# A change to a kernel

A Trainium2 kernel in raw Bass. Each change is traced through the code before it is run; then its result is given, and at the end why.

## The inputs

The reference program's inputs, by name, type and shape:

~~~text
x: float32 [3125, 256]
src: int32 [53125]
dst: int32 [53125]
edge_attr_3: float32 [53125, 3]
L0_gnn_W: float32 [256, 256]
L0_gnn_a_src: float32 [8, 32]
L0_gnn_a_dst: float32 [8, 32]
L0_gnn_edge_W: float32 [256, 3]
L0_gnn_edge_b: float32 [256]
L0_gnn_bias: float32 [256]
L1_gnn_W1l: float32 [256, 256]
L1_gnn_b1l: float32 [256]
L1_gnn_W1r: float32 [256, 256]
L1_gnn_W2l: float32 [256, 256]
L1_gnn_b2l: float32 [256]
L1_gnn_W2r: float32 [256, 256]
L1_gnn_W3l: float32 [256, 256]
L1_gnn_b3l: float32 [256]
L1_gnn_W3r: float32 [256, 256]
L2_gnn_W: float32 [256, 256]
L2_gnn_b: float32 [256]
L3_gnn_W0: float32 [256, 256]
L3_gnn_al0: float32 [4, 64]
L3_gnn_ar0: float32 [4, 64]
L3_gnn_b0: float32 [256]
L3_gnn_W1: float32 [256, 256]
L3_gnn_al1: float32 [4, 64]
L3_gnn_ar1: float32 [4, 64]
L3_gnn_b1: float32 [256]
~~~

## The kernel

This version passes the check below. Parts that the changes do not touch are left out, as marked.

~~~python
import concourse.bass as bass
from concourse import mybir
from contextlib import ExitStack
F32 = mybir.dt.float32
I32 = mybir.dt.int32
BF16 = mybir.dt.bfloat16
F16 = mybir.dt.float16
ALU = mybir.AluOpType
ACT = mybir.ActivationFunctionType
AX = mybir.AxisListType
N, E, D = 3125, 53125, 256
P = 128
FC = D // P
TILES = -(-E // P)
# ... lines 15 to 17 left out
CW = 4 * P
CHUNKS = [(0, P)] + [(lo, CW) for lo in range(P, NPAD, CW)]
NCH = len(CHUNKS)
ROW_OF = [lo // P for lo, _ in CHUNKS]
ROWS = NPAD // P
WIDE = NPAD + P
BIG = 1.0e30
EPS = 1e-5
TW = D + 16
T = 8
NG = TILES // T
SLOTS = T + 1
LAYERS = [("gat_edge", 8, D + 16), ("sum", 0, D), ("sum", 0, D), ("sum", 0, D), ("sum", 0, D),
          ("gat", 4, D + 8), ("gat", 4, D + 8)]
NL = len(LAYERS)
ATT = [l for l in range(NL) if LAYERS[l][0] != "sum"]
LN_STAGES = [0, 3, 4, 6]
ROOT_STAGES = [0, 1, 2, 3]
MEAN_LAYERS = [1, 2, 3]
DEN_STAGES = [0, 3, 5, 6]
FROM_ACT_STAGES = [3, 4, 5, 6]
LOADS = 20
LOADED = 16 * LOADS
CONSTS = 4 + 3 * 5
SUMS = [l for l in range(NL) if LAYERS[l][0] == "sum"]
STORES = [[0, 0]]
for _c in range(NCH * (NL + 1)):
# ... lines 45 to 52 stand in the diff
SUM_BUFS = 4
PENS = 3 * P + 1
TQ = TILES // 4
PARTS = 3
LANDED_BEFORE = {l: 16 * T * NG // SUM_BUFS * ATT.index(l) for l in ATT}
PACK = 4
PACKS = TILES // PACK
SPAN = 36
KEYS = ROWS * SPAN
CP = 13
NCK = PACKS // CP
CC = CP * SPAN
HQ = 5
NQ = ROWS // HQ
PIECE = HQ * CC // 2
HALVES = ((0, 13), (13, ROWS))
KEY_BUFS = 8
LO_TILES = 16
MORE_STEPS = 11
def is_last(g):
    return isinstance(g, int) and g == NG - 1
def gnn_program(nc, a, out, stop):
    last_stage = NL - 1 if stop is None else stop
    ctx = ExitStack()
    with ctx:
        def sb(name, shape, dt=F32):
            return ctx.enter_context(nc.sbuf_tensor(name, shape, dt))
# ... lines 80 to 97 left out
        ident16 = sb("ident16", [P, P], BF16)
# ... lines 99 to 107 left out
        base = sb("base", [P, NG], I32)
        last = sb("last", [1, NG], I32)
        windows = sb("windows", [1, NG], I32)
# ... lines 111 to 117 left out
        iota16 = sb("iota16", [P, KEYS], F16)
# ... lines 119 to 126 left out
        high_row = high_rows.rearrange("p (h e) -> p h e", h=2)
# ... lines 128 to 183 left out
        u, t = [part[0], part[1]], [part[2], part[3]]
        st = part[3]
        diag = rows[:, 4 * FC * CW:4 * FC * CW + CW]
        scaled_at = 4 * FC * CW + CW + 2 * 4 * D
        scaled = [rows[:, scaled_at + b * FC * CW:scaled_at + (b + 1) * FC * CW].rearrange("p (f n) -> p f n", f=FC) for b in range(2)]
        def tb(w, b):
            at = 4 * FC * CW + CW + b * 4 * w
            return rows[:, at:at + 4 * w].rearrange("p (k w) -> p k w", k=4)
        dst_by_group = rT[0:NG, 0, 0:T * P].bitcast(I32)
        in_tile = rT[0:NG, 0, T * P:T * P + T * P // 2].bitcast(BF16)
        first_of_tile = rT[0:NG, 0, 2 * T * P + 16:2 * T * P + 24].bitcast(I32)
        seg_of_tile = rT[0:TQ, 1, 0:4 * (P + 2)].bitcast(I32).rearrange("p (j w) -> p j w", j=4)
        ends_of_tile = rT[0:TQ, 0, 2 * T * P:2 * T * P + 8].rearrange("p (j k) -> p j k", j=2)
        pens_of_tile = rT[0:TQ, 1, 640:640 + 4 * PENS].rearrange("p (j w) -> p j w", j=4)
        ps = ctx.enter_context(nc.psum_tensor("ps", [P, 8, 512], F32))
        h_ps = ps[:, 0:2, 0:TW]
        enc_ps = ps[:, 4, 0:2 * D].rearrange("p (t d) -> p t d", t=2)
        chunk_ps = [ps[:, 2 * b:2 * b + 2, 0:CC] for b in range(2)]
        adj_ps = [ps[:, 2 * b:2 * b + 2, 0:HALVES[0][1] * SPAN] for b in range(4)]
        more_adj_ps = ps[:, 4:6, 0:HALVES[0][1] * SPAN]
        more_ps = ps[:, 6:8, 0:SPAN]
        alT_ps = ps[0:64, 5, 0:P]
        carry_ps = ps[0:64, 5, P:P + 2]
        edge_ps = ps[0:1, 5, 132:276]
        back_ps = ps[:, 5, 320:384]
        resc_ps = ps[:, 5, 384:384 + FC]
# ... lines 210 to 215 stand in the diff
        gat_den_ps = [ps[0:4, 2 + b, D:D + P] for b in range(2)]
        edge_den_ps = [ps[0:9, 2 + b, D:D + P] for b in range(2)]
        gat_node_ps = [ps[:, 6 + b, 0:D + 4] for b in range(2)]
        edge_node_ps = [ps[:, 6 + b, 0:TW] for b in range(2)]
        tables = {l: nc.dram_tensor(f"table{l}", (NPAD, LAYERS[l][2]), F32, kind="Internal").ap() for l in ATT}
        scores = {l: nc.dram_tensor(f"scores{l}", (NPAD, 4 * PARTS), BF16, kind="Internal").ap() for l in (5, 6)}
        in_tiles = nc.dram_tensor("in_tiles", (NG, T * P), BF16, kind="Internal").ap()
        attr_parts = nc.dram_tensor("attr_parts", (4 * PARTS * PARTS, PAD_E), BF16, kind="Internal").ap()
        w_edge_parts = nc.dram_tensor("w_edge_parts", (PARTS, 4, D), BF16, kind="Internal").ap()
        pen_ends = nc.dram_tensor("pen_ends", (2, TILES), F32, kind="Internal").ap()
        adjacency = nc.dram_tensor("adjacency", (NCK * NQ * P, HQ * CC), F16, kind="Internal").ap()
        inverse_degrees = nc.dram_tensor("inverse_degrees", (1, NPAD), F32, kind="Internal").ap()
        pen_rows = nc.dram_tensor("pen_rows", (TILES, PENS), F32, kind="Internal").ap()
        loaded = sem("loaded")
        consts = sem("consts")
        built = sem("built")
        src_landed = [sem(f"src_landed{b}") for b in range(SUM_BUFS)]
        span_landed = [sem(f"span_landed{q}") for q in range(4)]
        high_landed = [sem("high_landed0"), sem("high_landed1")]
        attr_landed = [sem("attr_landed0"), sem("attr_landed1")]
        edge_turned_ready = sem("edge_turned_ready")
        h_ready = sem("h_ready")
        prod_ready = sem("prod_ready")
        reduced = sem("reduced")
        rows_free = sem("rows_free")
        seg_landed = [sem("seg_landed0"), sem("seg_landed1")]
# ... lines 242 to 244 left out
        turned_hot_ready = sem("turned_hot_ready")
# ... lines 246 to 317 left out
        class Steps:
            def __init__(self, eng, s):
                self.eng, self.s, self.base, self.k, self.i, self.per = eng, s, 0, 0, 0, 0
# ... lines 321 to 330 left out
            def wait(self, at):
                self.eng.wait_ge(self.s, at)
# ... lines 333 to 338 left out
        def wait_alone(eng, s, value):
            eng.wait_ge(s, value)
            eng.sem_inc(passed, 1)
        def pair_loop(eng, step):
            for par in range(2):
                step(par, 0, par)
            with eng.Fori(1, NG // 2 - 1) as i:
                for par in range(2):
                    step(2 * i + par, i, par)
            for par in range(2):
                step(NG - 2 + par, NG // 2 - 1, par)
        class Turns:
            def __init__(self, eng, name):
                self.eng, self.reg = eng, eng.alloc_register(name)
                eng.reg_mov(self.reg, 0)
            def now(self):
                return self.eng.snap(self.reg, min_val=0, max_val=NL * (NG + PACKS + N // P + 1))
            def next(self):
                self.eng.reg_add(self.reg, self.reg, 1)
# ... lines 358 to 362 left out
        def further_windows(eng, count, most, body):
            n = eng.value_load(count, min_val=1, max_val=most)
            with eng.If(n > 1):
                with eng.Fori(1, n) as w:
                    body(w)
            eng.end_ifs()
        def tables_stored(eng, c):
            if c >= 0 and c // NCH in SUMS:
                eng.wait_ge(parts_ready, c - NCH + 1)
            elif c >= 0:
                eng.wait_ge(stored[c % 2], STORES[c + 1][c % 2])
        def layer_done(eng, l):
            if l in ATT:
                eng.wait_ge(added, NG * (ATT.index(l) + 1) + 1)
                eng.wait_ge(windows_done, NG * (ATT.index(l) + 1))
            else:
                eng.wait_ge(layer_added, l)
        def store_tables(sp, s):
            last = s == last_stage
            for i, (lo, n) in enumerate(CHUNKS):
                nk, b = n // P, (NCH * (s + 1) + i) % 2
                sp.wait_ge(row_out, ROWS * (s + 1) + lo // P + nk)
                w = D if last else LAYERS[s + 1][2]
                to = out if last else tables[s + 1]
                sp.dma_start(to[lo:lo + n, :].rearrange("(k p) w -> p k w", p=P), tb(w, b)[:, 0:nk, :]).then_inc(stored[b], 16)
                if not last and s + 1 in scores:
                    sp.wait_ge(split_ready, NCH * (s - 4) + i + 1)
                    sp.dma_start(scores[s + 1][lo:lo + n, :].rearrange("(k p) w -> p k w", p=P),
                                 split[:, b, 0:nk, :]).then_inc(stored[b], 16)
            if last:
                for c in (NCH * (s + 2) - 2, NCH * (s + 2) - 1):
                    tables_stored(sp, c)
        def src_rows(l, par):
            W = LAYERS[l][2]
            at = par * T * TW
            return rows[:, at:at + T * W].rearrange("p (t w) -> p t w", t=T)
        def rows_landed(eng, l, par, h):
            eng.wait_ge(src_landed[par], LANDED_BEFORE[l] + (h + 1) * 16 * T)
# ... lines 401 to 408 stand in the diff
                step(g, g // SUM_BUFS, g % SUM_BUFS)
                if chain:
                    chain.flat()
            for g in range(SUM_BUFS):
                alone(g)
            body = 2 * SUM_BUFS
            with eng.Fori(0, NG // body - 1) as i:
                if chain:
                    chain.enter(i, 2 * per)
                for j in range(body):
                    step(body * i + SUM_BUFS + j, 2 * i + 1 + j // SUM_BUFS, j % SUM_BUFS)
                if chain:
                    chain.leave(NG // body - 1)
# ... lines 422 to 428 stand in the diff
            return j % 2, 2 * h + j // 2
        def edge_pe(pe, l, turns, sum_turns):
            mm = nc.tensor.matmul
            H = 8
            TH = T * H
            HS = H * SLOTS
            pe.wait_ge(row_out, ROWS * (l + 1))
            pe.wait_ge(aside, ASIDE + 16)
            def encode(m, j, h, q):
                par, turn = pair_of(j, h)
                if q == 0:
                    pe.wait_ge(attr_landed[par], 16 * (turn + 1))
                if not (q == 0 and isinstance(m, int) and m == 0):
                    pe.wait_ge(enc_copied, 4 * m + q)
                for i in range(2):
                    k = 2 * q + i
                    ins = mm(enc_ps[:, i, :], attr[:, par, k * P:(k + 1) * P], w_enc[:, :], start=True, stop=True)
                ins.then_inc(enc_ready, 1)
            def spread(m, j, h, q):
                par, turn = pair_of(j, h)
                if q == 0:
                    pe.wait_ge(edge_turned_ready, m + 1)
                pe.wait_ge(span_landed[q], 32 * (m + 1))
                if not (q == 0 and isinstance(m, int) and m == 0):
                    pe.wait_ge(prod_ready, 4 * m + q)
                for i in range(2):
                    k = 2 * q + i
                    ins = mm(ps[:, i, 0:TW], edge_turned[:, par, k, :], spans[:, k, :], start=True, stop=True)
                ins.then_inc(h_ready, 1)
            def turn_scores(n):
                if not (isinstance(n, int) and n == 0):
# ... lines 460 to 462 left out
            def edges(n):
                wait_alone(pe, scans_ready, n + 1)
                for j, ends in ((0, fwd[0:TH + 1, P - 1:P]), (1, bwd[0:TH + 1, 0:1])):
                    ins = mm(edge_ps[:, j * HS:(j + 1) * HS], ends, edge_perm[:, j, :, :].rearrange("p h s -> p (h s)"),
                             start=True, stop=True)
                ins.then_inc(last_ready, 1)
            def carries(n):
                wait_alone(pe, carry_ready, n + 1)
                for j in range(2):
                    ins = mm(carry_ps[0:TH, j:j + 1], carry_th[:, j, 0:TH], one[:, :], start=True, stop=True)
# ... lines 473 to 476 left out
            def rescales(n, b):
                wait_alone(pe, ex_ready, n + 1)
                for f in range(FC):
                    ins = mm(resc_ps[:, f:f + 1], head_of[H][:, f, :], resc_h[b % 2][0:H, :], start=True, stop=True)
                ins.then_inc(resc_ready, 1)
            def sum_tiles(par, b, ks):
                for k in ks:
                    ins = mm(edge_node_ps[par], edge_hot[par][:, k, :], src_rows(l, b)[:, k, 0:TW],
# ... lines 485 to 495 left out
            def turn_sums(g, b):
                par = b % 2
                pe.wait_ge(node_copied, g + 1)
                if not (isinstance(g, int) and g == 0):
# ... lines 500 to 556 left out
        def adjacency_pe(pe):
            mm = nc.tensor.matmul
            pe.wait_ge(row_out, ROWS)
            for j in range(PACKS):
                if j >= 4:
                    pe.wait_ge(adj_copied, 2 * (j - 3))
                for k in range(PACK):
# ... lines 564 to 568 left out
                    for h, (at, end) in enumerate(HALVES):
                        ins = mm(adj_ps[j % 4][:, h, 0:(end - at) * SPAN], lo, hot[:, at * SPAN:end * SPAN],
# ... lines 571 to 573 left out
        def sum_pe(pe, l, turns, sum_turns):
            mm = nc.tensor.matmul
            pe.wait_ge(row_out, ROWS * (l + 1))
            for c in range(NCK):
                if c > 1:
                    pe.wait_ge(window_added, PACKS * (l - 1) + CP * (c - 1))
                for q in range(NQ):
# ... lines 581 to 583 left out
                    for i in range(HQ):
                        t = HQ * q + i
                        for f in range(FC):
                            for k in range(PARTS):
                                ins = mm(chunk_ps[c % 2][:, f, :], xp[k][:, t, f * P:(f + 1) * P], ring[q][:, i, :],
                                         start=t == 0 and k == 0, stop=t == ROWS - 1 and k == PARTS - 1)
                    ins.then_inc(piece_used, 1)
            def window(w):
                pe.wait_ge(more_ready, turns.now() + 1)
                for k in range(PACK):
                    for h, (at, end) in enumerate(HALVES):
                        ins = mm(more_adj_ps[:, h, 0:(end - at) * SPAN], more_lo_hot[:, k, :], more_key_hot[:, k, at * SPAN:end * SPAN],
# ... lines 596 to 599 left out
                for t in range(ROWS):
                    for f in range(FC):
                        for k in range(PARTS):
                            ins = mm(more_ps[:, f, :], xp[k][:, t, f * P:(f + 1) * P], of_tile[:, t, :],
# ... lines 604 to 608 left out
        def gat_pe(pe, l, turns, sum_turns):
            mm = nc.tensor.matmul
            H = 4
            TH = T * H
            ag, gl = NG * ATT.index(l), NG * (l - 5)
            pe.wait_ge(row_out, ROWS * (l + 1))
            def spread_scores(n, j, h):
                par = j % 2
                pe.wait_ge(turned_hot_ready, gl + n + 1)
                pe.wait_ge(near_copied, gl + n + 1)
                for k in range(T):
                    for part in range(PARTS):
                        ins = mm(er_ps[:, k * H:(k + 1) * H], turned_hot[:, par, k, :],
# ... lines 622 to 626 left out
            def edges(n):
                wait_alone(pe, scans_ready, ag + n + 1)
                for j, ends in ((0, fwd[0:TH + 1, P - 1:P]), (1, bwd[0:TH + 1, 0:1])):
                    ins = mm(edge_ps[:, j * H * SLOTS:(j + 1) * H * SLOTS], ends,
                             perm[:, j, :, :].rearrange("p h s -> p (h s)"), start=True, stop=True)
                ins.then_inc(last_ready, 1)
            def carries(n):
                wait_alone(pe, carry_ready, ag + n + 1)
                for j in range(2):
                    ins = mm(carry_ps[0:TH, j:j + 1], carry_th[:, j, 0:TH], one[:, :], start=True, stop=True)
# ... lines 637 to 640 left out
            def rescales(n, par):
                if not (isinstance(n, int) and n == 0):
                    pe.wait_ge(rescaled, ag + n)
                wait_alone(pe, ex_ready, ag + n + 1)
                for f in range(FC):
                    ins = mm(gat_resc_ps[:, f:f + 1], head_of[H][:, f, :], resc_h[par][0:H, :], start=True, stop=True)
                ins.then_inc(resc_ready, 1)
            def sum_tiles(par, b, ks):
                for k in ks:
                    ins = mm(gat_node_ps[par], gat_hot[par][:, k, :], src_rows(l, b)[:, k, 0:D + H],
                             start=k == 0, stop=k == T - 1)
                return ins
            def sums(g, b, half, ks):
                if ks[0] == 0:
                    pe.wait_ge(onehot_ready, ag + g + 1)
                pe.wait_ge(msg_ready, 2 * (ag + g) + half + 1)
                return sum_tiles(b % 2, b, ks)
            def turned(par):
                for f in range(FC):
                    nc.tensor.transpose(gat_ps[par][:, f * P:(f + 1) * P], gat_sums[:, par, f * P:(f + 1) * P], ident[:, :])
                return nc.tensor.transpose(gat_den_ps[par], gat_sums[:, par, D:D + H], ident[:, :])
            def turn_sums(g, b):
                par = b % 2
                pe.wait_ge(node_copied, ag + g + 1)
                pe.wait_ge(windows_done, ag + g - 1)
                turned(par).then_inc(sum_ready, 1)
                def window(w):
                    pe.wait_ge(more_ready, turns.now() + 1)
                    sum_tiles(par, b, range(T)).then_inc(more_nodes, 1)
                    pe.wait_ge(more_copied, sum_turns.now() + 1)
                    turned(par).then_inc(more_summed, 1)
# ... lines 672 to 694 stand in the diff
                if j > 1:
                    pe.wait_ge(near_held, 4 * (l - 5) + j - 1)
                for w in range(4 * PARTS):
                    ins = mm(near_ps[j % 2][:, w // 4, w % 4, :], near_of_tile[:, j, :].rearrange("p (n w) -> p n w", w=4 * PARTS)[:, :, w],
                             ident16[0:TQ, 0:TQ], start=True, stop=True)
                ins.then_inc(near_turned, 1)
            pe.wait_ge(near_held, 4 * (l - 4))
            spread_scores(0, 0, 0)
            turn_scores(0)
            edges(0)
            carries(0)
            turn_back(0)
            spread_scores(1, 1, 0)
            rescales(0, 0)
            gat_loop(pe, step)
        def node_pe(pe, s):
            mm = nc.tensor.matmul
            cb, rb = NCH * (s + 1), ROWS * (s + 1)
            last = s == last_stage
            root = s in ROOT_STAGES and not last
            w = D if last else LAYERS[s + 1][2]
            if s >= 0:
                layer_done(pe, s)
            if s in LN_STAGES:
                lb = NCH * LN_STAGES.index(s)
            def source(i):
# ... lines 721 to 726 left out
            def factors(i):
# ... lines 728 to 732 left out
                elif i > 0:
                    pe.wait_ge(to_act, NCH * FROM_ACT_STAGES.index(s) + i)
                if s == 3:
                    ins = mm(ps[:, 0, 0:n], deg_row[:, :], den[0:9, lo:lo + n], start=True, stop=True)
                else:
                    H = LAYERS[s][1]
                    pe.wait_ge(inv_ready, NCH * ATT.index(s) + i + 1)
                    for f in range(FC):
                        ins = mm(ps[:, f, 0:n], head_of[H][:, f, :], inv[0:H, i % 2, 0:n], start=True, stop=True)
                ins.then_inc(den_bc, 1)
            def mean(i):
                n = CHUNKS[i][1]
                pe.wait_ge(v_ready, lb + i + 1)
                for f in range(FC):
                    ins = mm(ps[:, 3, 0:n], mean_w[:, :], u[i % 2][:, f, 0:n], start=f == 0, stop=f == 1)
                ins.then_inc(mean_ready, 1)
            def variance(i):
# ... lines 750 to 753 left out
                for k in range(n // P):
                    for f in range(FC):
                        ins = mm(ps[:, 2, k:k + 1], t[i % 2][:, f, k * P:(k + 1) * P], mean_w[:, 0:1],
                                 start=f == 0, stop=f == 1)
                ins.then_inc(var_ready, 1)
            def spread_rstd(i):
                n = CHUNKS[i][1]
                pe.wait_ge(diag_ready, lb + i + 1)
                mm(ps[:, 2, 0:n], mean_w[:, :], diag[:, 0:n], start=True, stop=True).then_inc(rstd_ready, 1)
            def roots(i):
                n = CHUNKS[i][1]
                if i > 0:
                    pe.wait_ge(root_held, NCH * ROOT_STAGES.index(s) + i)
                wr = w_root[s + 1] if s < 3 else w_table[4]
                x = source(i)
                for f in range(FC):
                    for k in range(FC):
                        ins = mm(ps[:, 4 + f, 0:n], wr[:, k, f * P:(f + 1) * P], x[:, k, :], start=k == 0, stop=k == 1)
# ... lines 772 to 780 left out
            def table_row(x, k, into):
# ... lines 782 to 784 left out
                else:
                    for f in range(FC):
                        ins = mm(into, x[:, f, k * P:(k + 1) * P], w_table[s + 1][:, f, 0:w],
# ... lines 788 to 814 left out
        def edge_act(act, l):
            H = 8
            TH = T * H
            def hot(g, par, half):
                if half == 0:
                    if isinstance(g, int) and g == 0:
# ... lines 821 to 831 left out
            def encoded(m, q):
                at = 4 * m + q
                act.wait_ge(enc_ready, at + 1)
                if not (isinstance(at, int) and at < 2):
# ... lines 836 to 883 left out
        def gat_act(act, l):
            H = 4
            TH = T * H
            ag, gl = NG * ATT.index(l), NG * (l - 5)
# ... lines 888 to 902 left out
            def near_group(n, par):
                if not (isinstance(n, int) and n < 2):
                    act.wait_ge(er_ready, gl + n - 1)
# ... lines 906 to 936 left out
        def node_act(act, s):
# ... lines 938 to 940 left out
            if s in LN_STAGES:
                lb = NCH * LN_STAGES.index(s)
            if s in FROM_ACT_STAGES:
                fb = NCH * FROM_ACT_STAGES.index(s)
# ... lines 945 to 965 left out
            def roots_out(i):
                lo, n = CHUNKS[i]
                if s in ROOT_STAGES and not last:
                    act.wait_ge(root_ready, NCH * ROOT_STAGES.index(s) + i + 1)
# ... lines 970 to 1005 left out
        def edge_dve(dve, l, ch, turns, sum_turns):
# ... lines 1007 to 1012 left out
            def turned_hots(x, j, h):
                par, turn = pair_of(j, h)
                dve.wait_ge(high_landed[par], 16 * (turn + 1))
                V.tensor_scalar(edge_turned[:, par, :, :].rearrange("p t e -> p (t e)"), high_row[:, par, :], rank[:, 0:1],
# ... lines 1017 to 1022 left out
            def reductions(m, q):
                if q == 0 and not (isinstance(m, int) and m == 0):
# ... lines 1025 to 1033 left out
            def scans(n, j, h):
                par, turn = pair_of(j, h)
                tables_landed(dve, l, par, turn)
                dve.wait_ge(alT_ready, n + 1)
                aT, pn = alT_ps[0:TH, :], pens[0:TH, par, 0:P + 1]
                V.tensor_tensor_scan(fwd[0:TH, :], pn[:, 0:P], aT, -BIG, ALU.add, ALU.max)
                V.tensor_tensor_scan(bwd[0:TH, ::-1], pn[:, 1:P + 1][:, ::-1], aT[:, ::-1], -BIG, ALU.add,
                                     ALU.max).then_inc(scans_ready, 1)
# ... lines 1042 to 1107 left out
            def step(g, h, j):
# ... lines 1109 to 1114 left out
                if not (isinstance(g, int) and g == 0):
# ... lines 1116 to 1123 left out
                if n is not None:
                    scans(n, *of_n)
# ... lines 1126 to 1155 left out
            scans(0, 0, 0)
# ... lines 1157 to 1166 left out
            add_group(NG - 1, 1)
        def adjacency_dve(dve):
# ... lines 1169 to 1176 left out
            for t in range(TILES):
# ... lines 1178 to 1181 left out
                V.tensor_scalar(key_hot[t % KEY_BUFS], iota16[:, :], key[:, t:t + 1], None, ALU.is_equal).then_inc(key_made, 1)
        def sum_dve(dve, l, turns, sum_turns, more_turns):
# ... lines 1184 to 1216 left out
            def window(w):
# ... lines 1218 to 1229 left out
                turn, back, keys = more_at[:, 2:3], more_at[:, 3:4], more_at[:, 4:8]
                early_by, late_by = more_at[:, 8:12], more_at[:, 12:16]
                then(V.tensor_tensor(turn, of_w, more_before[:, bass.ds(j, 1)], ALU.subtract))
                then(V.tensor_scalar(back, turn, -float(SPAN), None, ALU.mult))
# ... lines 1234 to 1239 left out
                then(V.scalar_tensor_tensor(at_of, turn, float(SPAN), pack[:, bass.ds(j, 1)], ALU.mult, ALU.add))
                for k in range(PACK):
                    V.tensor_scalar(more_key_hot[:, k, :], iota16[:, :], keys[:, k:k + 1], None, ALU.is_equal)
                V.tensor_tensor(more_lo_hot, iota[:, 0:P].unsqueeze(1).broadcast_to([P, PACK, P]),
                                lo_of[:, bass.ds(j * PACK, PACK)].unsqueeze(2).broadcast_to([P, PACK, P]), ALU.is_equal).then_inc(more_ready, 1)
                at = V.value_load(at_of[0:1, :], min_val=0, max_val=N)
                dve.wait_ge(more_nodes, sum_turns.now() + 1)
                for h, (lo, hi) in enumerate(HALVES):
                    ins = V.tensor_copy(more_adj[:, lo * SPAN:hi * SPAN], more_adj_ps[:, h, 0:(hi - lo) * SPAN])
                ins.then_inc(more_copied, 1)
                sum_turns.next()
                dve.wait_ge(more_summed, turns.now() + 1)
                win = acc[:, :, bass.ds(at, SPAN)]
                if mean:
                    then(V.tensor_tensor(weighed[0], more_ps, norm[:, bass.ds(at, SPAN)].unsqueeze(1).broadcast_to([P, FC, SPAN]), ALU.mult))
                else:
                    then(V.tensor_copy(weighed[0], more_ps))
                assert steps[0] == MORE_STEPS
                V.tensor_tensor(win, win, weighed[0], ALU.add).then_inc(more_added, 1)
                dve.wait_ge(more_added, turns.now() + 1)
                turns.next()
                more_turns.next()
            further_windows(dve, more_total[0:1, 0:1], PACKS, window)
            dve.sem_inc(layer_added, 1)
        def gat_dve(dve, l, ch, turns, sum_turns):
            V = nc.vector
            H = 4
            TH = T * H
            HS = H * SLOTS
            ag, gl = NG * ATT.index(l), NG * (l - 5)
            node_reg = dve.alloc_register(f"node{l}")
# ... lines 1271 to 1277 stand in the diff
                rows_landed(dve, l, b, h)
# ... lines 1279 to 1285 stand in the diff
                V.tensor_tensor_scan(bwd[0:TH, ::-1], pn[:, 1:P + 1][:, ::-1], aT[:, ::-1], -BIG, ALU.add,
                                     ALU.max).then_inc(scans_ready, 1)
            def carry(n, par):
                dve.wait_ge(last_ready, ag + n + 1)
                pr = gat_pen_row[0:1, par * 2 * HS:(par + 1) * 2 * HS]
                V.tensor_tensor_scan(carry_row[0:1, 0:HS], pr[:, 0:HS], edge_ps[:, 0:HS], -BIG, ALU.add, ALU.max)
                ch.then(V.tensor_tensor_scan(carry_row[0:1, HS:2 * HS][:, ::-1], pr[:, HS:2 * HS][:, ::-1],
                                             edge_ps[:, HS:2 * HS][:, ::-1], -BIG, ALU.add, ALU.max))
                V.tensor_copy(perm[TH:TH + 1, 0, :, 0:1],
                              carry_row[0:1, 0:HS].rearrange("o (h s) -> o h s", h=H)[:, :, T:SLOTS])
                into = carry_row[0:1, 0:2 * (HS + 1)].rearrange("o (j x) -> o j x", j=2)[:, :, 0:HS]
                V.tensor_copy(carry_th[:, :, 0:TH].rearrange("o j (t h) -> o j h t", h=H),
                              into.rearrange("o j (h s) -> o j h s", h=H)[:, :, :, 0:T]).then_inc(carry_ready, 1)
            def maxima(n, par):
                dve.wait_ge(scans_ready, ag + n + 1)
                ch.then(V.tensor_tensor(gat_max_ps, fwd[0:TH, :], bwd[0:TH, :], ALU.max))
                dve.wait_ge(carryT_ready, ag + n + 1)
                for j, into in ((0, gat_max_ps), (1, segmax[0:TH, :])):
                    ch.then(V.scalar_tensor_tensor(into, pens[0:TH, par, P + 1 + j * P:2 * P + 1 + j * P],
                                                   carry_ps[0:TH, j:j + 1], gat_max_ps, ALU.add, ALU.max))
                V.tensor_tensor(shifted[0:TH, :], alT_ps[0:TH, :], segmax[0:TH, :], ALU.subtract)
                V.tensor_scalar(rescale[0:H, :], carry_ps[0:H, 0:1], segmax[0:H, 0:1], 0.0, ALU.subtract,
                                ALU.min).then_inc(shift_ready, 1)
                dve.sem_inc(seg_free, 1)
            def messages(g, b, half):
                if half == 0:
                    dve.wait_ge(ex_ready, ag + g + 1)
# ... lines 1313 to 1330 left out
                dve.wait_ge(added, ag + g + 1)
                dve.wait_ge(rescaled, ag + g + 1)
                dve.wait_ge(sum_ready, ag + g + 1)
                add_window(node, par).then_inc(added, 1)
                def window(w):
                    for k in range(T):
                        ins = V.tensor_scalar(gat_hot[par][:, k, :], iota[:, bass.ds(w * P, P)],
                                              local[:, bass.ds(g * T + k, 1)], None, ALU.is_equal)
                    ins.then_inc(more_ready, 1)
                    start = V.value_load(base[0:1, bass.ds(g, 1)], min_val=0, max_val=N)
                    dve.reg_mov(node_reg, start + w * P)
                    dve.wait_ge(more_nodes, sum_turns.now() + 1)
                    V.tensor_copy(gat_sums[:, par, :], gat_node_ps[par]).then_inc(more_copied, 1)
                    sum_turns.next()
                    dve.wait_ge(more_summed, turns.now() + 1)
                    add_window(V.snap(node_reg, min_val=0, max_val=N), par).then_inc(more_added, 1)
                    dve.wait_ge(more_added, turns.now() + 1)
                    turns.next()
                further_windows(dve, windows[0:1, bass.ds(g, 1)], T, window)
                dve.sem_inc(windows_done, 1)
                dve.sem_inc(rows_free, 1)
            def step(g, h, j):
                n = None if is_last(g) else g + 1
                b, hn = next_group(j, h, 1)
                if n is not None:
                    edge_scores(n, b, hn)
                messages(g, j, 0)
# ... lines 1358 to 1364 stand in the diff
                if n is not None:
                    carry(n, b % 2)
                rescale_node(g, j % 2)
                if n is not None:
                    maxima(n, b % 2)
            edge_row = perm[TH:TH + 1, :, :, :]
            V.memset(fwd[TH:TH + 1, :], 1.0)
            V.memset(bwd[TH:TH + 1, :], 1.0)
            ch.then(V.memset(edge_row, 0.0))
            ch.then(V.memset(edge_row[:, 0, :, 0:1], -BIG))
# ... lines 1375 to 1381 stand in the diff
            ch.flat()
            gat_loop(dve, step, ch, GAT_STEPS)
            add_group(NG - 1, 1)
        def node_dve(dve, s, ch):
            V = nc.vector
            rb = ROWS * (s + 1)
            last = s == last_stage
            layer_done(dve, s)
            rows_of = slice(0, 9 if s == 0 else LAYERS[s][1])
            if s in LN_STAGES:
                lb = NCH * LN_STAGES.index(s)
            if s in FROM_ACT_STAGES:
                fb = NCH * FROM_ACT_STAGES.index(s)
            def both(x):
                return x.unsqueeze(1).broadcast_to([P, FC, x.shape[-1]])
            def reciprocals(i):
                if s not in ATT or i >= NCH:
                    return
                lo, n = CHUNKS[i]
                x = inv[rows_of, i % 2, 0:n]
                if s == 0 and i > 1:
                    dve.wait_ge(deg_held[i % 2], 16 * (i // 2))
                ch.then(V.tensor_scalar(x, den[rows_of, lo:lo + n], floor[rows_of, :] if s == 0 else 1e-30, None, ALU.max))
                V.reciprocal(x, x).then_inc(inv_ready, 1)
            def inputs(i):
                if i >= NCH:
                    return
# ... lines 1409 to 1412 left out
                if s in DEN_STAGES:
                    dve.wait_ge(den_bc, NCH * DEN_STAGES.index(s) + i + 1)
                if s in ATT:
# ... lines 1416 to 1471 left out
            if s in ATT + [3, 4]:
# ... lines 1473 to 1501 left out
            if not last:
                if s + 1 in ATT:
# ... lines 1504 to 1507 left out
        def _(sp):
# ... lines 1509 to 1523 left out
            load(base[:, :], a["base_row"].partition_broadcast(P))
            load(last[:, :], a["last_row"])
            load(pack[:, :], a["pack_row"].partition_broadcast(P))
            load(last_of_pack[:, :], a["last_pack_row"].partition_broadcast(P))
# ... lines 1528 to 1538 left out
            sp.dma_start(in_tiles[:, :], in_tile).then_inc(aside, 16)
# ... lines 1540 to 1557 left out
            def inverses_out():
# ... lines 1559 to 1563 left out
                sp.dma_start(norm[:, :], inverse_degrees[0:1, :].partition_broadcast(P)).then_inc(norm_loaded, 16)
# ... lines 1565 to 1575 left out
            def high_of(x, par):
                sp.dma_start(high_row[:, par, :], in_tiles[bass.ds(x, 1), :].partition_broadcast(P)).then_inc(high_landed[par], 16)
            def edge_tables(x, h, par):
                early = isinstance(x, int) and x < 2
                if isinstance(x, int) and x == 0:
                    high_of(0, 0)
                    high_of(1, 1)
                elif not is_last(x):
                    sp.wait_ge(edge_turned_ready, x)
                    high_of(x + 1, 1 - par)
                if not early:
                    sp.wait_ge(enc_ready, 4 * x - 4)
                sp.dma_start(attr[:, par, :], attr_parts[:, bass.ds(x * T * P, T * P)]).then_inc(attr_landed[par], 16)
                for q in range(4):
                    if not (early and x == 0):
                        sp.wait_ge(h_ready, 4 * x + q - 3)
                    for k in (2 * q, 2 * q + 1):
                        node = sp.value_load(tile_base[0:1, bass.ds(x * T + k, 1)], min_val=0, max_val=NPAD - P)
                        sp.dma_start(spans[:, k, :], tables[0][bass.ds(node, P), :]).then_inc(span_landed[q], 16)
                sp.wait_ge(seg_free, x + 1)
                sp.dma_start(pens[0:T * 8, par, :], pen_rows[bass.ds(x * T, T), :].unsqueeze(1).broadcast_to([T, 8, PENS])
                             ).then_inc(seg_landed[par], 16)
                for j in range(2):
                    at = (2 * par + j) * 8 * SLOTS
                    sp.dma_start(edge_pen_row[0:1, at:at + 8 * SLOTS].rearrange("o (h s) -> o h s", h=8)[:, :, 1 - j:SLOTS - j],
                                 pen_ends[j:j + 1, bass.ds(x * T, T)].unsqueeze(1).broadcast_to([1, 8, T])
                                 ).then_inc(seg_landed[par], 16)
            for l in ATT:
                if l >= n_edge_layers:
                    break
                kind, H, _ = LAYERS[l]
                def seg(g, h, par, l=l, H=H):
                    sp.wait_ge(seg_free, NG * ATT.index(l) + g + 1)
                    sp.dma_start(pens[0:T * H, par, :],
                                 pen_rows[bass.ds(g * T, T), :].unsqueeze(1).broadcast_to([T, H, PENS])).then_inc(seg_landed[par], 16)
                    for j in range(2):
                        at = (2 * par + j) * H * SLOTS
# ... lines 1613 to 1619 stand in the diff
                    pair_loop(sp, edge_tables)
                    inverses_out()
                    for m in SUMS:
                        if m <= last_stage:
                            load_adjacency(m)
# ... lines 1625 to 1636 stand in the diff
        def _(pool):
            one_left = Steps(pool, consts)
            one_left.then(nc.gpsimd.memset(ident[:, :], 0.0))
            one_left.then(nc.gpsimd.affine_select(out=ident[:, :], in_=ident[:, :], compare_op=ALU.not_equal, fill=1.0,
                                                  base=0, pattern=[[-1, P]], channel_multiplier=1))
            one_left.then(nc.gpsimd.iota(iota[:, :], pattern=[[1, T * P]], base=0, channel_multiplier=0,
                                         allow_small_or_imprecise_dtypes=True))
            one_left.then(nc.gpsimd.iota(rank[:, :], pattern=[[0, 1]], base=0, channel_multiplier=1,
                                         allow_small_or_imprecise_dtypes=True))
            def band(x, pattern, base, mult, width, base2=None):
                one_left.then(nc.gpsimd.memset(x, 1.0))
                one_left.then(nc.gpsimd.affine_select(out=x, in_=x, compare_op=ALU.is_ge, fill=0.0,
                                                      base=base, pattern=pattern, channel_multiplier=mult))
                one_left.then(nc.gpsimd.affine_select(out=x, in_=x, compare_op=ALU.is_ge, fill=0.0, base=width - 1 - base,
                                                      pattern=[[-s, n] for s, n in pattern], channel_multiplier=-mult))
            for H in (8, 4):
                band(head_of[H][:, :, :], [[P, FC], [1, P]], 0, -(D // H), D // H)
                band(head_col[H][:, :, :], [[P, FC], [-(D // H), H]], 0, 1, D // H)
            band(deg_row[:, :], [[0, P]], -8, 1, 1)
            assert one_left.k == CONSTS
            pool.sem_inc(seg_free, 2)
            pool.wait_ge(loaded, LOADED)
            splitting = Steps(pool, split_step)
            def split_rows(l):
                for i, (lo, n) in enumerate(CHUNKS):
                    nk, b, at = n // P, (NCH * l + i) % 2, lo // P
                    wait_alone(pool, row_out, ROWS * l + at + nk)
# ... lines 1664 to 1680 left out
            for l in range(n_edge_layers):
                kind = LAYERS[l][0]
                if kind == "sum":
                    split_rows(l)
                    continue
                ag = NG * ATT.index(l)
                if kind == "gat":
# ... lines 1688 to 1690 left out
                if kind == "gat":
# ... lines 1692 to 1695 left out
                for g in range(NG):
                    par = g % SUM_BUFS
                    if kind == "gat" and g == 2:
# ... lines 1699 to 1701 left out
                    for k in range(T):
                        if kind == "gat" and g > 0 and k == T // 2:
                            wait_alone(pool, er_ready, NG * (l - 5) + g)
# ... lines 1705 to 1708 left out
                        if rests(kind, g, k):
                            wait_alone(pool, src_landed[par], LANDED_BEFORE[l] + g // SUM_BUFS * 16 * T + 16 * (k + 1))
        @block.tensor
        def _(pe):
            mm = nc.tensor.matmul
            pe.wait_ge(consts, CONSTS)
            def score_weights(n, cols, m):
                for k in range(FC):
                    ins = mm(ps[:, m, 0:cols] if n == 0 else ps[:, 1 + n, m * cols:(m + 1) * cols],
# ... lines 1718 to 1736 left out
            for l in range(n_edge_layers):
                {"gat": gat_pe, "sum": sum_pe, "gat_edge": edge_pe}[LAYERS[l][0]](pe, l, turns, sum_turns)
                node_pe(pe, l)
        @block.scalar
        def _(act):
# ... lines 1742 to 1746 left out
            for l in range(n_edge_layers):
                if LAYERS[l][0] == "gat_edge":
                    edge_act(act, l)
                elif LAYERS[l][0] == "gat":
# ... lines 1751 to 1753 left out
        def _(dve):
# ... lines 1755 to 1787 left out
            V.tensor_tensor(by_group(local), by_group(dst_idx), base[:, :].unsqueeze(2).broadcast_to([P, NG, T]), ALU.subtract)
# ... lines 1789 to 1792 left out
            V.tensor_copy(iota16[:, :], iota[:, 0:KEYS])
# ... lines 1794 to 1812 left out
            V.tensor_tensor(of_tile(in_tile), of_tile(dst_by_group), first_of_tile.unsqueeze(2).broadcast_to([NG, T, P]), ALU.subtract)
# ... lines 1814 to 1827 left out
            V.tensor_copy(ident16[:, :], ident[:, :])
# ... lines 1829 to 1845 left out
            for l in range(n_edge_layers):
# ... lines 1847 to 1849 left out
                elif LAYERS[l][0] == "gat":
# ... lines 1851 to 1859 left out
def lay_out(x, src, dst, edge_attr_3, **w):
# ... lines 1861 to 1873 left out
    o["dst_groups"] = dst_p[1:-1].reshape(NG, T * P)
    seg = np.stack([dst_p[t * P:t * P + P + 2] for t in range(TILES)])
    o["dst_seg"] = seg
# ... lines 1877 to 1895 left out
def kernel(**inputs):
# ... lines 1897 to 1902 left out
    for name in INS:
        arr = np.ascontiguousarray(o[name])
        arrays[f"in_{name}"] = arr
        args[name] = nc.dram_tensor(f"in_{name}", arr.shape, mybir.dt.from_np(arr.dtype), kind="ExternalInput").ap()
    out = nc.dram_tensor("out_x", (NPAD, D), F32, kind="ExternalOutput").ap()
# ... lines 1908 to 1910 left out
~~~

## The check

Each version is built for the chip and then run in the instruction-level simulator with its race detector on. The run must end, and the outputs must be finite and agree with the reference within bounds. A version can fail by a data race, a semaphore race, a deadlock, NaN or inf, wrong values, a read of memory that it has not written, or a refusal by the build. The simulator fills memory that was never written with NaN and refuses most reads of bytes that still belong to an earlier tile.

## Change 1, to the kernel above

~~~diff
--- before.py
+++ after.py
@@ -45,8 +45,8 @@
     _l = _c // NCH
     _in_hbm = 0 if _l in SUMS else 32 if _l in (5, 6) else 16
     STORES.append([v + _in_hbm * (b == _c % 2) for b, v in enumerate(STORES[-1])])
-SEG_BEFORE = {0: 0, 5: 24 * NG, 6: 56 * NG}
-SEG_LOADS = {0: 48, 5: 64, 6: 64}
+SEG_BEFORE = {l: 24 * NG * ATT.index(l) for l in ATT}
+SEG_LOADS = 48
 ATTR = 4 * PAD_E // P
 HEAD = D // 8 + 1
 ASIDE = 16 * (4 + 3 * 4)
@@ -210,6 +210,7 @@
         er_ps = ps[:, 4, 0:4 * T]
         near_ps = [ps[:, 3 * b:3 * b + 3, 0:4 * TQ].rearrange("p c (w q) -> p c w q", w=4) for b in range(2)]
         gat_resc_ps = ps[:, 0, 0:FC]
+        idle_ps = ps[:, 0, 128:512]
         gat_ex_ps = [ps[:, 1, b * 4 * T:(b + 1) * 4 * T].rearrange("p (t h) -> p t h", t=T) for b in range(2)]
         gat_max_ps = ps[0:32, 1, 128:256]
         gat_ps = [ps[:, 2 + b, 0:D] for b in range(2)]
@@ -401,8 +402,6 @@
         def rests(kind, g, k):
             if kind == "gat_edge":
                 return k % 4 == 3
-            if kind == "gat":
-                return k % 8 == 7
             return False
         def gat_loop(eng, step, chain=None, per=0):
             def alone(g):
@@ -422,7 +421,7 @@
             for g in range(NG - body, NG):
                 alone(g)
         def tables_landed(eng, l, par, h):
-            eng.wait_ge(seg_landed[par], SEG_BEFORE[l] + SEG_LOADS[l] * (h + 1))
+            eng.wait_ge(seg_landed[par], SEG_BEFORE[l] + SEG_LOADS * (h + 1))
         def next_group(j, h, ahead):
             return (j + ahead) % SUM_BUFS, h + (j + ahead) // SUM_BUFS
         def pair_of(j, h):
@@ -672,23 +671,32 @@
                     turns.next()
                     sum_turns.next()
                 further_windows(pe, windows[0:1, bass.ds(g, 1)], T, window)
+            def keep_warm(k):
+                for _ in range(k):
+                    mm(idle_ps, ident16[:, :], iota16[:, 0:384], start=True, stop=True)
             def step(g, h, j):
                 n = None if is_last(g) else g + 1
                 if n is not None:
+                    keep_warm(2)
                     turn_scores(n)
                 sums(g, j, 0, range(0, 4))
                 if n is not None:
+                    keep_warm(2)
                     edges(n)
                     if not is_last(n):
+                        keep_warm(3)
                         spread_scores(n + 1, *next_group(j, h, 2))
                 sums(g, j, 1, range(4, 6))
                 if n is not None:
+                    keep_warm(2)
                     carries(n)
                 sum_tiles(j % 2, j, range(6, 8)).then_inc(node_ready, 1)
                 if n is not None:
+                    keep_warm(3)
                     turn_back(n)
                 turn_sums(g, j)
                 if n is not None:
+                    keep_warm(2)
                     rescales(n, (j + 1) % 2)
             pe.wait_ge(near_gathered, 64 * (l - 4))
             for j in range(4):
@@ -1271,7 +1279,7 @@
             grid = lambda x: x[:, 0:TH].rearrange("p (t h) -> p t h", h=H)
             def turned_hots(n, j, h):
                 par, turn = pair_of(j, h)
-                tables_landed(dve, l, par, turn)
+                dve.wait_ge(high_landed[par], 16 * (NG // 2 * ATT.index(l) + turn + 1))
                 V.tensor_scalar(turned_hot[:, par, :, :].rearrange("p t e -> p (t e)"), high_row[:, par, :], rank[:, 0:1],
                                 None, ALU.is_equal).then_inc(turned_hot_ready, 1)
             def edge_scores(n, b, h):
@@ -1279,7 +1287,9 @@
                 dve.wait_ge(er_ready, gl + n + 1)
                 ch.then(V.tensor_tensor(grid(al), er_ps.rearrange("p (t h) -> p t h", h=H), src_rows(l, b)[:, :, D:D + H], ALU.add))
                 V.scalar_tensor_tensor(al3[:, 0:TH], al[:, 0:TH], 0.2, al[:, 0:TH], ALU.mult, ALU.max).then_inc(al_ready, 1)
-            def scans(n, par):
+            def scans(n, j, h):
+                par, turn = pair_of(j, h)
+                tables_landed(dve, l, par, turn)
                 dve.wait_ge(alT_ready, ag + n + 1)
                 aT, pn = alT_ps[0:TH, :], pens[0:TH, par, 0:P + 1]
                 V.tensor_tensor_scan(fwd[0:TH, :], pn[:, 0:P], aT, -BIG, ALU.add, ALU.max)
@@ -1358,7 +1368,7 @@
                 if not (isinstance(g, int) and g == 0):
                     add_group(g - 1, (j - 1) % 2)
                 if n is not None:
-                    scans(n, b % 2)
+                    scans(n, b, hn)
                     if not is_last(n):
                         turned_hots(n + 1, *next_group(j, h, 2))
                 messages(g, j, 1)
@@ -1375,7 +1385,7 @@
             ch.then(V.memset(edge_row[:, 1, :, T:SLOTS], -BIG))
             turned_hots(0, 0, 0)
             edge_scores(0, 0, 0)
-            scans(0, 0)
+            scans(0, 0, 0)
             carry(0, 0)
             maxima(0, 0)
             turned_hots(1, 1, 0)
@@ -1613,7 +1623,13 @@
                         sp.dma_start(gat_pen_row[0:1, at:at + H * SLOTS].rearrange("o (h s) -> o h s", h=H)[:, :, 1 - j:SLOTS - j],
                                      pen_ends[j:j + 1, bass.ds(g * T, T)].unsqueeze(1)
                                      .broadcast_to([1, H, T])).then_inc(seg_landed[par], 16)
-                    sp.dma_start(high_row[:, par, :], in_tiles[bass.ds(g, 1), :].partition_broadcast(P)).then_inc(seg_landed[par], 16)
+                def high(g, par, gl=NG * (l - 5)):
+                    if isinstance(g, int) and g < 2:
+                        if gl > 0:
+                            sp.wait_ge(turned_hot_ready, gl)
+                    else:
+                        sp.wait_ge(turned_hot_ready, gl + g - 1)
+                    high_of(g, par)
                 if l == 0:
                     store_tables(sp, -1)
                     store_adjacency()
@@ -1625,12 +1641,15 @@
                 else:
                     if l == 5:
                         sp.wait_ge(layer_added, len(SUMS))
+                    high(0, 0)
+                    high(1, 1)
                     seg(0, 0, 0)
-                    seg(1, 0, 1)
                     store_tables(sp, l - 1)
                     with sp.Fori(1, NG // 2) as i:
                         for par in range(2):
-                            seg(2 * i + par, i, par)
+                            high(2 * i + par, par)
+                            seg(2 * i + par - 1, i, 1 - par)
+                    seg(NG - 1, NG // 2 - 1, 1)
             if last_stage >= 4:
                 store_tables(sp, last_stage)
         @block.gpsimd
~~~

### Trace

1. The hunks, in order.
   - SEG_BEFORE/SEG_LOADS: every attention layer now counts 48 per group on `seg_landed[par]`.
   - `idle_ps = ps[:, 0, 128:512]`: new view of PSUM bank 0, beside `gat_resc_ps = ps[:, 0, 0:FC]`.
   - `rests`: the gat wait on `src_landed` at k == 7 goes.
   - `tables_landed`: the constant is a scalar.
   - `gat_pe`: `keep_warm` matmuls write `idle_ps` before six kinds of work.
   - `turned_hots`: waits on `high_landed[par]`.
   - `scans`: new arguments; it waits on `seg_landed` itself. Both call sites change.
   - SP: the `high_row` load leaves `seg` for `high`, and the gat schedule becomes high(0), high(1), seg(0), stores, a loop, seg(NG-1).

2. Semaphore totals. TILES = ceil(53125/128) = 416, NG = 52, so 26 groups per parity. Each `seg` issues pens plus two end loads, 3*16 = 48. 26*48 = 1248 = 24*52. ATT = [0, 5, 6] gives bases 0, 1248, 2496. Layer 0 already has 48 per group in `edge_tables`. The counts agree.

3. `high_landed`. Layer 0: x = 0 loads groups 0 and 1, x = 1..50 loads x+1, and x = 51 loads none, so 52 loads and 26*16 = 416 per parity. Layer 5 group 0 waits for 16*(26*1+0+1) = 432; layer 6 group 0 waits for 16*53 = 848. Both match one extra load over the base.

4. Does `high` overwrite a `high_row` half still being read? Group g uses half g % 2, last read by `turned_hots(g-2)`. `sp.wait_ge(turned_hot_ready, gl + g - 1)` is met once g-1 groups of the layer, 0..g-2, are turned. For g = 2 the wait is gl+1, for g = 25 gl+24, for g = 51 gl+50. At layer 6, g = 0 and 1 wait for 52, all of layer 5. At layer 5 gl = 0 and no wait stands there, but `sp.wait_ge(layer_added, len(SUMS))` follows the DVE's edge layer and all sum layers. The overwrite question closes.

5. Is there a cycle on SP? i = 1: high(2) needs hot 0, turned in the prologue before any pens are needed; seg(1) needs `seg_free` base+2, which the initial 2 gives; high(3) needs hot 1, which the DVE makes after `maxima(0, 0)`, needing only seg(0), already issued; seg(2) needs maxima(0). i = 2: high(4) needs hots(2), after scans(1) in step 0, and seg(1) was issued; seg(3) needs maxima(1); high(5) needs hots(3), after scans(2), with seg(2) issued. i = 25: high(50), seg(49), high(51), seg(50), then seg(51, 25, 1). Before high(g) the segs up to g-2 are out, while hots(g-2) needs scans(g-3) only. No cycle. In the loop `seg(2 * i + par - 1, i, 1 - par)` gives group 2i-1 parity 1 and group 2i parity 0, as wanted.

6. Are pens and `gat_pen_row` read after landing? `scans` calls `tables_landed` for its own group; `carry` and `maxima` for that group come later on the same engine. scans(51) waits for base + 48*26, met by the final seg. That replaces the cover that `turned_hots` gave.

7. `rests`. The removed Pool wait was `wait_alone(pool, src_landed[par], ...)` at k = 7. The wait guarding reuse of a row buffer and the gather lines are left out. Consumers still use `rows_landed`, 16*T per group, on one semaphore per buffer. Whether more gathers in flight strain the Pool queue's descriptor carveout cannot be formed from the printed lines; no fault is claimed.

8. Operands of `keep_warm`. `ident16` is [128, 128] bf16, `iota16` has KEYS = 25*36 = 900 f16 columns, so 0:384 is in range. Output is 384 fp32 columns, 1536 bytes at byte 512, ending at 2048: one bank. Both sources are set-up constants written by the DVE long before layer 5. 16-bit bf16 against f16 already occurs with `xp[k]` and `ring[q]`. Legal.

9. Does `start=True` damage `gat_resc_ps`? The Trainium skill's PSUM page says the flag clears written-bits over the bank and not data. Each rescales column is a single start/stop matmul, so no open sum is lost. Values stay right.

10. Who else uses bank 0 while `keep_warm` writes it? `rescales(n)` writes `gat_resc_ps` in bank 0 and increments `resc_ready`; another engine, ScalarE or VectorE since only those can read PSUM, reads it and then `rescaled` rises. The reader's line is left out, but the PE's own `pe.wait_ge(rescaled, ag + n)` before the next rescales exists to protect that read. Does a wait stand between rescales and the next idle matmul? Prologue: `rescales(0, 0)`, then `gat_loop(pe, step)`; step(0) opens with `keep_warm(2)`. Nothing waits in between. Middle trip: step 9 ends `keep_warm(2)`, `rescales(10, ...)`, and step 10 opens `keep_warm(2)` at once. The first wait on `rescaled` for group 10 is in rescales(11), at the end of step 10.

11. Could the later idle matmuls be saved by other waits? That would not matter: the opening pair has none. The read of group n's factors starts once `resc_ready` rises, exactly when the PE goes on to two 384-column writes in the same bank and the same partitions. The views have disjoint columns, 0:2 against 128:512, but the PSUM page says a different address in the same bank and quadrant still collides, and that guarding must be by bank × quadrant. The reader covers all 128 partitions, so all quadrants are shared.

12. Does the older code keep that rule here? Bank 0 in the gat loop held only `gat_resc_ps`, guarded by `rescaled`. `near_ps[0]` also covers bank 0, but `pe.wait_ge(near_held, 4 * (l - 4))` closes that before the loop. After the loop `node_pe` starts with `layer_done`. The idle writes are the only new tenant and the only one without a guard.

13. Weighing. Counts, table order and operands hold. The fault is an unordered PE write against another engine's read of PSUM bank 0, open from step 0 of layer 5 on every group, since no semaphore path joins them. The doubt left is whether the detector compares whole banks or just bytes; by bytes the two views are disjoint and the values would be right. The forecast is a PSUM bank conflict between `keep_warm` and the read of `gat_resc_ps`.

Verdict before the run: it fails with a data race (chance of passing: 30 in 100).

### Result

The version failed with a data race.

~~~text
PsumBankConflict: PSUM bank conflict (core 0): DVE READ(ps) and the earlier PE WRITE(ps) both use PSUM bank 0, partitions 0-31, and nothing orders them: the earlier instruction is PE instruction #8263 and engine DVE is only synchronized with PE instructions through #8225.
Prior Instruction I-17154 :  PE Matmult out=[dt.float32@ps_set+128:[[4096, 128], [1, 384]]] in=[dt.float16@iota16_set:[[900, 128], [1, 384]], dt.bfloat16@ident16_set:[[128, 128], [1, 128]]] start_tensor_calc=True stop_tensor_calc=True tile_size=(128, 128) tile_position=(0, 0) 
Current Instruction I-40673 : DVE TensorTensor out=[dt.float32@acc_set:R[DVE_tmp_40676][[6656, 128], [3328, 2]]] in=[dt.float32@acc_set:R[DVE_tmp_40676][[6656, 128], [3328, 2]], dt.float32@ps_set:[[4096, 128], [1, 2]]] op=AluOpType.mult 
  F
~~~

## Trying a fix

Step 10 found it. Earlier PE #8263 is `keep_warm` writing `ps_set+128`, 384 columns of bank 0; the current DVE multiply likely reads `gat_resc_ps`, and DVE knows PE only through #8225. Idle writes need a bank without a pending reader: the opposite-parity `gat_node_ps` bank, already copied.

~~~diff
--- before.py
+++ after.py
@@ -211,5 +211,5 @@
         near_ps = [ps[:, 3 * b:3 * b + 3, 0:4 * TQ].rearrange("p c (w q) -> p c w q", w=4) for b in range(2)]
         gat_resc_ps = ps[:, 0, 0:FC]
-        idle_ps = ps[:, 0, 128:512]
+        idle_ps = [ps[:, 6 + b, 128:512] for b in range(2)]
         gat_ex_ps = [ps[:, 1, b * 4 * T:(b + 1) * 4 * T].rearrange("p (t h) -> p t h", t=T) for b in range(2)]
         gat_max_ps = ps[0:32, 1, 128:256]
@@ -672,9 +672,9 @@
                     sum_turns.next()
                 further_windows(pe, windows[0:1, bass.ds(g, 1)], T, window)
-            def keep_warm(k):
-                for _ in range(k):
-                    mm(idle_ps, ident16[:, :], iota16[:, 0:384], start=True, stop=True)
             def step(g, h, j):
                 n = None if is_last(g) else g + 1
+                def keep_warm(k):
+                    for _ in range(k):
+                        mm(idle_ps[(j + 1) % 2], ident16[:, :], iota16[:, 0:384], start=True, stop=True)
                 if n is not None:
                     keep_warm(2)
~~~

During step g the idle bank holds group g-1, whose copy `turn_sums` awaited through `node_copied` and, for further windows, `more_copied`. `sums(g + 1)` reopens it with `start=True`, so overwritten columns and cleared bits do no harm. Bank 0 keeps only the guarded rescales. Bank 7 in step 0 relies on the wait for `row_out`. The left-out readers and the changed load schedule could still hide a second fault, but the printed waits favour a pass. Chance of passing: 86 in 100.

The patched version passed the check.

The run confirms that the reported conflict is gone and that no other fault showed; it was not run on a chip. The patch cures the fault: every filler stays, with its count and width, and no wait is added. Only the bank changes, and nothing is given up. The message's read of two columns from the start of `ps` on 128 partitions has the place and size of `gat_resc_ps`. That `rescale_node` makes this read, and the cover by `row_out` before step 0, rest on left-out lines. No run tested the other hunks alone.

## Why change 1 failed

The deciding rule, from the message and the Trainium skill's PSUM page, is exclusion by bank × quadrant, not by byte.

Before the change, bank 0 in the gat loop had one PE writer, `rescales`, and its `pe.wait_ge(rescaled, ag + n)` kept each write behind the previous read. The fillers write before that wait.

On a chip an overlap raises `PSUM_COLLISION` and can corrupt the read (not run).

The trace in hindsight. The forecast was right. Steps 10 and 12 decided it and hold: filler writes against the read of the factors, in bank 0, with no guard by `rescaled`.

Step 11 is false: "That would not matter: the opening pair has none" and the read "starts once `resc_ready` rises". The DVE's step runs `carry(n, b % 2)` before `rescale_node(g, j % 2)`, and `carry` waits on `last_ready`, which `edges(n)` raises. So the opening pair and the pair before `edges(n)` precede the read. The fillers from the `keep_warm(3)` after `edges(n)` to the one before `turn_back(n)` are exposed. Whether the last pair, before `rescales(n)`, is exposed rests on left-out lines.

Step 13 is false: "on every group". Group 51's factors are read in step 51, which has no filler, so groups 0 to 50 are exposed, 51 of 52.

The doubt over bytes or banks is settled: banks. Step 8's mixed dtypes in `xp[k]` and `ring[q]` rest on left-out lines; the message's operands show the mix was accepted. Step 7's descriptor room was left open; the patched version passes the check.

To carry over. When filler matmuls are given spare columns of a PSUM bank, find every other engine's read or write in that bank and quadrant, and follow the waits of both engines to see which fillers are ordered before it or after it and which are unordered.
